# A change to a kernel

A Trainium2 kernel in raw Bass. Each change is traced through the code before it is run; then its result is given, and at the end why.

## The inputs

From the reference program:

~~~python
kernel_name = 'mk_gnn_resnorm_d4_gnn_r8_aa80c3'
~~~

The reference program's inputs, by name, type and shape:

~~~text
x: float32 [256, 768]
src: int32 [4352]
dst: int32 [4352]
edge_type_3: int32 [4352]
edge_type_34: int32 [4352]
L0_gnn_query_embs: float32 [8, 64, 768]
L0_gnn_W_rel1: float32 [3, 768, 768]
L0_gnn_W_root1: float32 [768, 768]
L0_gnn_b1: float32 [768]
L0_gnn_W_rel2: float32 [3, 768, 768]
L0_gnn_W_root2: float32 [768, 768]
L0_gnn_b2: float32 [768]
L0_gnn_Wg: float32 [768, 1536]
L0_gnn_bg: float32 [768]
L0_gnn_Wq: float32 [768, 1536]
L0_gnn_bq: float32 [768]
L1_gnn_W: float32 [768, 768]
L1_gnn_b: float32 [768]
L2_gnn_W1: float32 [3, 768, 768]
L2_gnn_q1: float32 [768, 4]
L2_gnn_k1: float32 [768, 4]
L2_gnn_b1: float32 [768]
L2_gnn_W2: float32 [3, 768, 768]
L2_gnn_q2: float32 [768, 1]
L2_gnn_k2: float32 [768, 1]
L2_gnn_b2: float32 [768]
L3_gnn_W_rel: float32 [34, 768, 768]
L3_gnn_W_root: float32 [768, 768]
L3_gnn_b_rgcn: float32 [768]
L3_gnn_W_gcn: float32 [768, 768]
L3_gnn_b_gcn: float32 [768]
~~~

## The kernel

This version passes the check below. Parts that the changes do not touch are left out, as marked.

~~~python
from contextlib import ExitStack
from itertools import product
import concourse.bass as bass
from concourse import mybir
P = 128
F32 = mybir.dt.float32
F32R = mybir.dt.float32r
BF16 = mybir.dt.bfloat16
I32 = mybir.dt.int32
ALU = mybir.AluOpType
ACT = mybir.ActivationFunctionType
AX = mybir.AxisListType
NODES, FEAT, EDGES = 256, 768, 4352
NT = NODES // P
KC = FEAT // P
EC = EDGES // P
HALF = FEAT // 2
# ... lines 18 to 32 left out
    return 0 if n == 1 else 4
def by_dve(n):
# ... lines 35 to 40 stand in the diff
CAP = 2 * P
THIRD = FEAT // 3
PAIRS34 = R34 // 2
SIDE = P // NT
# ... lines 45 to 49 left out
def build(nc, A):
    with ExitStack() as ctx:
        def sb(name, shape, dt=F32):
            return ctx.enter_context(nc.sbuf_tensor(name, shape, dt))
        def sem(name):
            return ctx.enter_context(nc.semaphore(name))
        PS = ctx.enter_context(nc.psum_tensor("PS", [P, 8, 512], F32))
        at_w = (nc.sbuf_base + 63) // 64 * 64
        W = [sb(f"W{i}", [P, KC, FEAT]) for i in range(2)]
        WR = [nc.alloc_sbuf_tensor_at(f"WR{i}", [P, KC, FEAT], F32R, offset=at_w + i * KC * FEAT * 4) for i in range(2)]
        xN, xT = sb("xN", [P, NT, FEAT]), sb("xT", [P, KC, NODES])
        xTR = nc.alloc_sbuf_tensor_at("xTR", [P, KC, NODES], F32R, offset=at_w + (2 * KC + NT) * FEAT * 4)
        at_h = (nc.sbuf_base + 63) // 64 * 64
        hN, hT = sb("hN", [P, NT, FEAT]), sb("hT", [P, KC, NODES])
        biasN = sb("biasN", [P, 6, FEAT])
# ... lines 65 to 67 left out
        BG = nc.alloc_sbuf_tensor_at("BG", [33, FEAT], F32R, offset=at_h + 1024 * 20)
        ROWS2F = nc.alloc_sbuf_tensor_at("ROWS2F", [33, P], F32, offset=at_h + 1024 * 23)
        ROWS2 = nc.alloc_sbuf_tensor_at("ROWS2", [33, P], F32R, offset=at_h + 1024 * 23 + 512)
        AI = sb("AI", [P, NT, NODES])
# ... lines 72 to 75 left out
        MT = [put(f"MT{i}", [P, KC, NODES], F32, 6 * i) for i in range(2)]
        CNT = put("CNT", [P, R3, NT, NODES], F32, 12)
        NRM = put("NRM", [P, R3, NT, NODES], F32, 18)
# ... lines 79 to 81 left out
        iota1, iotab = sb("iota1", [P, NODES]), sb("iotab", [P, NODES], BF16)
        relid = sb("relid", [P, R34])
        keys = sb("keys", [P, 4, EC], I32)
        keyf = sb("keyf", [P, 4, EC])
        ekey = sb("ekey", [P, 2, EC])
# ... lines 87 to 100 left out
        def view(t, at, n, dt=F32):
# ... lines 102 to 112 left out
        qT = [MT[0], MT[1]]
# ... lines 114 to 121 left out
        E = [put(f"E{i}", [P, EC, NODES], BF16, 72 + 17 * i)[:] for i in range(2)]
# ... lines 123 to 130 left out
        SC = [view(arena, 9216 + 768 * i, 768) for i in range(2)]
        EX = [view(arena, 10752 + 768 * i, 768) for i in range(2)]
        TS = [put(f"T{x}", [P, KC, NODES], F32R, 6 * i) for i, x in enumerate(("hi", "lo"))]
# ... lines 134 to 150 left out
        XS = [nc.alloc_sbuf_tensor_at(f"X{x}", [P, NT, FEAT], F32R, offset=at_h + 6144 * i) for i, x in enumerate(("hi", "lo"))]
        turned = lambda a: a.rearrange("(t p) n -> p t n", t=KC)
        WgT, WqT = A["WgT"], A["WqT"]
        gate_w = [WgT[0:FEAT], WqT[0:FEAT], WqT[FEAT:]]
        stream = [WgT[FEAT:], A["W_root1"]] + [A["W_rel1"][r] for r in range(R3)] + gate_w
        stream += [A["W_root2"]] + [A["W_rel2"][r] for r in range(R3)] + gate_w
        stream += [A["L1_W"]] + [A["W1"][r] for r in range(R3)] + [A["W2"][r] for r in range(R3)] + [A["L3_root"]]
# ... lines 158 to 163 stand in the diff
              [nc.alloc_sbuf_tensor_at(f"Y{x}{b}", [P, HALF], F32R, offset=at_h + 1024 * 12 + 3072 * (b - 1) + 1536 * i)
               for b in range(2, 2 + 3)] for i, x in enumerate(("hi", "lo"))]
        OS = [put(f"OS{j}", [P, 2, NODES], BF16, 22 + j) for j in range(2)]
        OT = [put(f"OT{j}", [P, 2, P], BF16, 107 + 0.5 * j) for j in range(2)]
# ... lines 168 to 181 left out
        slot_tabb = nc.dram_tensor("slot_tabb", (R34 * NODES,), BF16).ap()
        S1L = put("S1L", [P, EC, NODES], BF16, 24)
# ... lines 184 to 191 stand in the diff
        w_used = sem("w_used")
        pool_step, consts = sem("pool_step"), sem("consts")
        bg_hi, bg_ready, half_read = sem("bg_hi"), sem("bg_ready"), sem("half_read")
        dve_step = sem("dve_step")
        sel_ready, s1_ready, e_ready = sem("sel_ready"), sem("s1_ready"), sem("e_ready")
        chunk_ready = sem("chunk_ready")
        cnt_summed, cnt_copied = sem("cnt_summed"), sem("cnt_copied")
# ... lines 199 to 201 left out
        q_done, qg_hi, qg_ready = sem("q_done"), sem("qg_hi"), sem("qg_ready")
# ... lines 203 to 220 left out
        wt_hi, wt_ready, wt_used, ts_ready = sem("wt_hi"), sem("wt_ready"), sem("wt_used"), sem("ts_ready")
        xr_copied, xr_turned, xrT_copied = sem("xr_copied"), sem("xr_turned"), sem("xrT_copied")
        qk_done, qkn_copied = sem("qk_done"), sem("qkn_copied")
        key_spread, score_done, max_ready, exp_done = sem("key_spread"), sem("score_done"), sem("max_ready"), sem("exp_done")
# ... lines 225 to 227 left out
        qkb_in, row_half, qk_made = sem("qkb_in"), sem("row_half"), sem("qk_made")
# ... lines 229 to 239 left out
        msum_done, ms_hi, ms_ready, w_hi, w_lo, y_done, y_hi, y_ready, scat_done, ct_ready = (
            sem(n) for n in ("msum_done", "ms_hi", "ms_ready", "w_hi", "w_lo", "y_done", "y_hi", "y_ready", "scat_done", "ct_ready"))
# ... lines 242 to 249 stand in the diff
            for m, w in enumerate(stream):
                if m in (6, 13):
                    g = m // 13
                    if g == 0:
                        sp.wait_ge(slot_found, EC)
                    else:
                        sp.wait_ge(wl_used, 3 * (R3 + 1))
                    for h in range(2):
                        queries(g, 0, h)
                if m in (9, 16):
                    g = m // 16
                    for u, h in product(range(1, UNITS), range(2)):
                        past = g * STEPS + (u - 1) * UB + (h + 1) * QUADS
# ... lines 263 to 279 stand in the diff
                r, q = divmod(n, 2)
                if n < 4:
                    if q == 0:
                        sp.wait_ge(w_used, FIRST34 - 1 + r)
                else:
                    sp.wait_ge(w_lo, n - 3)
                cols = slice(q * HALF, (q + 1) * HALF)
                sp.dma_start(W[(FIRST34 + r) % 2][:, :, cols], turned(A["L3_rel"][r])[:, :, cols]).then_inc(rel_w_in[r % 2][q], 16)
            m = FIRST34 + R34
            sp.wait_ge(w_lo, 2 * R34 - 2)
            sp.dma_start(W[m % 2][:], turned(A["L3_gcn"])).then_inc(w_in[m % 2], 16)
            for t in range(NT):
                sp.wait_ge(ln_done, 2 * 3 + t + 1)
                sp.dma_start(A["out"][t * P:(t + 1) * P, :], xN[:, t, :]).then_inc(out_done, 16)
            sp.wait_ge(out_done, 16 * NT)
        @block.gpsimd
        def _(pool):
            steps = [0]
            def then(ins):
                steps[0] += 1
                ins.then_inc(pool_step, 1)
                pool.wait_ge(pool_step, steps[0])
# ... lines 302 to 324 left out
            nc.gpsimd.affine_select(out=ident[:], in_=ident[:], compare_op=ALU.not_equal, fill=1.0, base=0,
                                    pattern=[[-1, P]], channel_multiplier=1).then_inc(consts, 1)
            pool.wait_ge(consts, 2)
            pool.wait_ge(bg_hi, 2)
            nc.gpsimd.tensor_tensor(BG[32:33, :], biasN[32:33, 5, :], BG[32:33, :].bitcast(F32), ALU.subtract).then_inc(bg_ready, 1)
            pool.wait_ge(bg_ready, 1)
            pool.wait_ge(w_in[0], 16)
            pool.dma_start(xN[:], A["x"].rearrange("(t p) f -> p t f", p=P)).then_inc(x_in, 16)
            pool.dma_start(xT[:], turned(A["xT"])).then_inc(x_in, 16)
            def third_lo_first(w):
                part = third_turned(WR[(1 + w // 3) % 2], w % 3)
# ... lines 336 to 341 stand in the diff
            pool.dma_start(RELT[:], A["t34"].partition_broadcast(R34)).then_inc(rel_in, 16)
            third_lo_first(2)
            for i, n in enumerate(("b1", "b2", "bq")):
                pool.dma_start(biasT[:, i, :], A[n].rearrange("(t p) -> p t", t=KC), allow_slow_non_contiguous=True).then_inc(relu_bias_in, 16)
# ... lines 346 to 351 left out
            pool.dma_start(qk1[:, :, 0:2 * HEADS1], turned(A["qk1"])).then_inc(small_in, 16)
# ... lines 353 to 358 left out
            def split_piece(g, n):
# ... lines 360 to 362 left out
                if n < 6:
                    q, ks = 0, slice(n // 2 * 2, n // 2 * 2 + 2)
                else:
                    i = (n - 6) // 2
                    q, ks = 1 + i // 6, slice(i % 6, i % 6 + 1)
# ... lines 368 to 398 left out
        def _(pe):
            def weights(m):
                pe.wait_ge(w_in[m % 2], 16 * (m // 2 + 1))
            def keep_busy(count, bank):
                for _ in range(count):
                    pe.matmul(PS[:, bank, 0:NODES], iotab[:, 0:P], iotab[:], start=True, stop=True)
# ... lines 405 to 448 left out
            def counts(n, e, bank=4, S1=S1):
                pe.wait_ge(e_ready, n + 1)
                pe.wait_ge(cnt_copied, n)
                for s in range(NT):
                    for c in range(EC):
                        mm = pe.matmul(PS[:, bank, s * NODES:(s + 1) * NODES], S1[:, c, s * P:(s + 1) * P], E[e][:, c, :],
                                       start=c == 0, stop=c == EC - 1)
                mm.then_inc(cnt_summed, 1)
            def spread_counts(n, cnt, bank=5):
                pe.wait_ge(cnt_copied, n + 1)
                pe.wait_ge(nrm_ready, n)
# ... lines 460 to 476 stand in the diff
                    if not isinstance(n, int) or n * 3 + j > 1:
# ... lines 478 to 484 left out
            def turn_part(j):
                for t in range(NT):
                    for k in (2 * j, 2 * j + 1):
                        bank, at = (6 + t, k) if k < 4 else (5, 2 * t + k - 4)
                        mm = pe.transpose(PS[:, bank, at * P:(at + 1) * P], hT[:, k, t * P:(t + 1) * P], ident[:])
                return mm
            def to_turned(bank, N, ready=None, between=None):
                for t in range(NT):
                    if t and between:
                        between()
                    if ready:
                        ready(t)
                    for k in range(KC):
# ... lines 498 to 513 stand in the diff
                for s in range(NT):
                    mm = pe.matmul(PS[:, 6 + h, s * NODES:(s + 1) * NODES], S1[:, c, s * P:(s + 1) * P], E[1][:, c, :],
# ... lines 516 to 525 stand in the diff
            pe.wait_ge(consts, 2)
            pe.wait_ge(cnt_copied, 2)
# ... lines 528 to 535 stand in the diff
            def first_product(p):
                turn = 0
                T = (TS[0], xTR if p == 0 else TS[1])
# ... lines 539 to 579 left out
            for g in range(2):
                m0 = 1 + 7 * g
                src = xN if g == 0 else hN
# ... lines 583 to 622 left out
                if g:
                    pe.wait_ge(w_used, m0 + 4)
# ... lines 625 to 631 stand in the diff
                def sums(c):
# ... lines 633 to 770 left out
            def rows(n, bank, after_second=None):
                for q in range(3):
# ... lines 773 to 776 left out
                    for t in range(NT):
                        at = 3 * t + q
# ... lines 779 to 789 left out
            to_turned(0, xN, ready=lambda t: pe.wait_ge(ln_done, 2 + t + 1), between=lambda: keep_busy(16, 3)).then_inc(x_turned, 1)
            u0 = 0
            for l, H in enumerate((HEADS1, 1)):
# ... lines 793 to 795 left out
                if l == 0:
# ... lines 797 to 800 left out
                    queries_keys(1)
# ... lines 802 to 812 stand in the diff
                    for r in rs if l == 0 else ():
                        mm = pe.matmul(PS[:, 4 - h % 2 * 2 + r // 2, (r % 2) * NODES:(r % 2 + 1) * NODES],
                                       pick[:, HEADS1 + h:HEADS1 + h + 1].to_broadcast([P, P]),
# ... lines 816 to 821 stand in the diff
                def turn_probs(u):
                    pe.wait_ge(p_ready, u + 1)
                    if u > u0:
                        pe.wait_ge(pt_copied, u)
# ... lines 826 to 838 stand in the diff
                            mm = pe.matmul(PS[:, bank, 0:width], PT[u % 2][:, c, :],
                                           XR[:, c // NT, c % NT, at:at + width], start=c == 0, stop=c == R3 * NT - 1)
                        mm.then_inc(att_sum, 1)
                if l == 0:
                    spread_keys(0, range(R3 - 1))
# ... lines 844 to 847 left out
                    spread_keys(0, (R3 - 1,))
                    turn_queries((R3 - 1,))
# ... lines 850 to 864 stand in the diff
                    for t in range(NT):
                        if t:
                            keep_busy(18, 7)
# ... lines 868 to 870 left out
                                              hN[:, t, k * P:(k + 1) * P], ident[:])
# ... lines 872 to 878 stand in the diff
                            pe.wait_ge(ts_ready if a else ts_hi, 3 * 2 + k // 2 + 1)
                        mm = pe.matmul(PS[:, 2 * t + h, 0:HALF], XTS[a][:, k, t * P:(t + 1) * P], halves[b][:, k, :],
                                       start=a == b == k == 0, stop=a == 1 and k == KC - 1)
                return mm
            def count_pair(p):
                pe.wait_ge(oh_ready, p + 1)
# ... lines 885 to 940 left out
            def last_product():
# ... lines 942 to 944 left out
                pe.wait_ge(w_in[m % 2], 16 * (FIRST34 // 2 + 1))
                natural(0, hT, W[m % 2], ready=sums_ready(2), half_sem=rows_done).then_inc(w_used, 1)
# ... lines 947 to 949 left out
            to_turned(4, xN, ready=lambda t: pe.wait_ge(ln_done, 2 * 2 + t + 1), between=first_counts).then_inc(x_turned, 1)
            overflow = pe.value_load(flag[0:1, 0:1])
            with pe.If(overflow < 1):
                root_half(0, 0)
                count_slots(0)
                root_half(0, 1)
                pe.wait_ge(xs_ready, 1)
                sum_sources(0, 0)
# ... lines 958 to 964 stand in the diff
                        if s == 3 and p + 1 < PAIRS34:
# ... lines 966 to 968 left out
                        if p + 1 < PAIRS34:
# ... lines 970 to 974 left out
                            elif s == 2:
# ... lines 976 to 978 left out
                last_product()
# ... lines 980 to 986 stand in the diff
                spread_counts(R3, A34[0])
                def relation(r, j, nxt=True, last=False):
# ... lines 989 to 991 left out
                    aggregate(r + 2 * R3, xN, N34[j])
# ... lines 993 to 1000 left out
                    pe.sem_inc(w_lo, 2)
# ... lines 1002 to 1011 left out
        def _(act):
# ... lines 1013 to 1054 left out
            for g in range(2):
# ... lines 1056 to 1128 left out
                for j in range(3):
                    act.wait_ge(aq_summed, 3 * g + j + 1)
                    for m in (2 * j, 2 * j + 1):
                        ins = nc.scalar.activation(alphaT[:, m, :], hqT[:, m, :], ACT.Sigmoid, bias=biasT[:, 2, m:m + 1])
# ... lines 1133 to 1155 left out
            def third_hi(w):
# ... lines 1157 to 1162 left out
                nc.scalar.copy(WT[0][w % 2][:], W[m % 2][:, :, q * THIRD:(q + 1) * THIRD]).then_inc(wt_hi, 1)
# ... lines 1164 to 1172 left out
            u0 = 0
            for l, H in enumerate((HEADS1, 1)):
                def rows_out(r):
                    act.wait_ge(wt_used, 3 * (l * R3 + r + 1))
                    nc.scalar.copy(XR[:, r].rearrange("p t f -> p (t f)"),
# ... lines 1178 to 1186 stand in the diff
                            nc.scalar.copy(XT[:, 2, 2:4, :], PS[:, 7, :].rearrange("p (k n) -> p k n", k=2)).then_inc(xrT_act, 1)
                        if w + 2 < 18:
                            third_hi(w + 2)
                        if w == 0:
# ... lines 1191 to 1205 stand in the diff
                        ins = nc.scalar.activation(SC[u % 2][:, r * NODES:(r + 1) * NODES],
                                                   PS[:, 4 - h % 2 * 2 + r // 2, (r % 2) * NODES:(r % 2 + 1) * NODES], ACT.Identity,
                                                   bias=qkN[:, t, r, h:h + 1])
                    if r == R3 - 1:
                        ins.then_inc(score_done, 1)
                def turned_probs(u):
                    act.wait_ge(p_turned, u + 1)
                    nc.scalar.copy(PT[u % 2], PS[:, 6:8, :].rearrange("p b (c n) -> p (b c) n", c=4)[:, 0:R3 * NT, :]
                                   ).then_inc(pt_copied, 1)
                if l == 0:
                    for t in range(NT):
# ... lines 1217 to 1233 stand in the diff
                        for t in range(NT):
                            act.wait_ge(elu_min, NT * i + t + 1)
                            nc.scalar.activation(flat_rows(xT, t)[:, cols], flat_rows(MT[0], t)[:, cols], ACT.Exp).then_inc(elu_exp, 1)
                    act.wait_ge(h_turned, 1)
                    turned_hi(4)
            for h in range(2):
                act.wait_ge(w_in[ROOT_M % 2], 16 * (ROOT_M // 2 + 1))
                nc.scalar.copy(ROOT[h][:], W[ROOT_M % 2][:, :, h * HALF:(h + 1) * HALF]).then_inc(wt_hi, 1)
# ... lines 1242 to 1245 left out
            for i in range(3):
                nc.scalar.copy(XTS[0][:, 2 * i:2 * i + 2, :], PS[:, 4 + i, :].rearrange("p (k n) -> p k n", k=2)).then_inc(ts_hi, 1)
            def weight_hi(w):
                if w >= 2 * R34:
# ... lines 1250 to 1255 stand in the diff
            def counts_hi(p):
                act.wait_ge(b_done, p + 1)
# ... lines 1258 to 1312 left out
        def _(dve):
            steps = [0]
            def then(ins):
                steps[0] += 1
                ins.then_inc(dve_step, 1)
                dve.wait_ge(dve_step, steps[0])
            V = nc.vector
            def onehot(out, key):
                for c in range(EC):
                    ins = V.tensor_scalar(out[:, c, :], iotab[:], key[:, c:c + 1], None, ALU.is_equal)
                return ins
            then(V.memset(eps[:], 1e-5))
            dve.wait_ge(keys_in, 64)
            then(V.tensor_copy(keyf[:], keys[:]))
            then(V.tensor_scalar(keyf[:, 0:2, :], keyf[:, 0:2, :], 1.0, None, ALU.add))
            dve.wait_ge(consts, 1)
            then(V.scalar_tensor_tensor(out=ekey[:, 0, :], in0=keyf[:, 2, :], scalar=1.5, in1=keyf[:, 1, :], op0=ALU.is_lt, op1=ALU.mult))
            then(V.tensor_scalar(ekey[:, 1, :], keyf[:, 2, :], STEP - 1.0, 1.0, ALU.mult, ALU.add))
            for c in range(EC):
                V.tensor_scalar(S1[:, c, :], iotab[:], keyf[:, 0, c:c + 1], None, ALU.is_equal)
                V.tensor_scalar(E[1][:, c, :], iotab[:], ekey[:, 0, c:c + 1], ekey[:, 1, c:c + 1], ALU.is_equal, ALU.mult
# ... lines 1334 to 1340 stand in the diff
                low, high = (CNT[:, 0], CNT[:, 1]) if h == 0 else (NRM[:, 1], NRM[:, 2])
                then(V.tensor_scalar(NRM[:, 0], both, STEP / 4, 1.0 / STEP, ALU.subtract, ALU.mult))
# ... lines 1343 to 1348 stand in the diff
                dve.wait_ge(deg_spread, n + 1)
                then(V.tensor_scalar(RC[:, 0, :], PS[:, 7, n % 2 * NODES:(n % 2 + 1) * NODES], 1.0, None, ALU.max))
                then(V.reciprocal(RC[:, 1, :], RC[:, 0, :]))
                V.tensor_tensor(NRM[:, n], CNT[:, n], RC[:, 1, :].unsqueeze(1).to_broadcast([P, NT, NODES]), ALU.mult
                                ).then_inc(nrm_ready, 1)
            def query_lo(t):
                for j, h in product(range(2), range(2)):
                    dve.wait_ge(qg_hi, 4 * t + 2 * j + h + 1)
                    V.tensor_tensor(query_rows(1, t, j, h), query_sums(t, j, h), query_rows(0, t, j, h).bitcast(F32),
                                    ALU.subtract).then_inc(qg_ready, 1)
            def sums_lo_first(r):
                for j in range(3):
                    dve.wait_ge(mt_hi, 3 * r + j + 1)
                    V.tensor_tensor(TS[1][:, 2 * j:2 * j + 2, :], PS[:, 6 + j % 2, :].rearrange("p (k n) -> p k n", k=2),
                                    TS[0][:, 2 * j:2 * j + 2, :].bitcast(F32), ALU.subtract).then_inc(mt_copied, 1)
# ... lines 1364 to 1381 left out
            for s in range(NT):
                ins = V.tensor_tensor(AI[:, s, s * P:(s + 1) * P], AI[:, s, s * P:(s + 1) * P], ident[:], ALU.add)
# ... lines 1384 to 1403 left out
            for t in range(NT):
                ins = V.tensor_tensor_scan(INCL[:, t * P:(t + 1) * P], ones[0:R34, 0:1].to_broadcast([R34, P]),
                                           PRES[:, t * P:(t + 1) * P], 0.0, ALU.mult, ALU.add)
            then(ins)
            for t in range(NT):
                side = slice(t * P, (t + 1) * P)
                ins = V.scalar_tensor_tensor(out=SLOT1[:, side], in0=INCL[:, side], scalar=float(t * SIDE), in1=PRES[:, side],
# ... lines 1411 to 1533 left out
            def normalise_first():
                for t in range(NT):
                    ins = V.bn_aggr(mv[:, t, :], stats[:, t, :, :])
# ... lines 1537 to 1557 left out
            def gcn_out(n, bias):
# ... lines 1559 to 1561 left out
                for t in range(NT):
                    for h in range(2):
# ... lines 1564 to 1570 left out
                        ins = V.bn_stats(stats[:, t, h, :], xv)
                    then(ins)
                    normalise_tile(2 * n, t)
            def pair_onehots(p, j):
                if p and j == 0:
                    dve.wait_ge(c_done, p)
                for e in range(2):
                    key = KS[:, 4 * p + 2 * j + e, :]
                    V.tensor_scalar(OS[j][:, e, :], iotab[:], key[:, 0:1], None, ALU.is_equal)
                    ins = V.tensor_scalar(OT[j][:, e, :], iotab[:, 0:P], key[:, 1:2], None, ALU.is_equal)
                if j == 1:
                    ins.then_inc(oh_ready, 1)
# ... lines 1583 to 1590 stand in the diff
            def third_lo(w):
                n, q = divmod(w, 3)
                dve.wait_ge(wt_hi, w + 1)
                V.tensor_tensor(WT[1][w % 2][:], W[n % 2][:, :, q * THIRD:(q + 1) * THIRD], WT[0][w % 2][:].bitcast(F32),
                                ALU.subtract).then_inc(wt_ready, 1)
                if q == 2:
                    dve.wait_ge(wt_ready, w + 1)
                    dve.sem_inc(w_used, 1)
            def rows_lo_turned(l):
                for i in range(3):
                    dve.wait_ge(ts_hi, 3 * l + i + 1)
                    V.tensor_tensor(TS[1][:, 2 * i:2 * i + 2, :], PS[:, 4 * l + i, :].rearrange("p (k n) -> p k n", k=2),
                                    TS[0][:, 2 * i:2 * i + 2, :].bitcast(F32), ALU.subtract).then_inc(ts_ready, 1)
# ... lines 1604 to 1608 left out
            u0 = 0
            for l, (H, bias) in enumerate(((HEADS1, 2), (1, 3))):
# ... lines 1611 to 1615 left out
                for x in [2, 3, 4, 5, 6, "r0", 7, 8, "r1", 9, "r2"]:
# ... lines 1617 to 1631 left out
                    if l == 1:
                        for t in range(NT):
# ... lines 1634 to 1636 left out
                            else:
# ... lines 1638 to 1641 left out
                                row = PS[:, 0:3, :].rearrange("p b n -> p (b n)")[:, t * FEAT:(t + 1) * FEAT]
                            for c in range(2):
                                n = 4 * r + 2 * t + c
                                if n >= 4:
# ... lines 1646 to 1653 stand in the diff
                    V.tensor_copy(qkN[:, :, 0:R3 - 1, :], turned_queries[:, :, 0:R3 - 1, :]).then_inc(qkn_copied, 1)
                    dve.wait_ge(qk_done, 3)
# ... lines 1656 to 1666 stand in the diff
                    h, t = divmod(u, NT)
                    cols = slice(h * (FEAT // H), (h + 1) * (FEAT // H))
                    dve.wait_ge(att_sum, u + 1)
                    V.scalar_tensor_tensor(out=hN[:, t, cols], in0=PS[:, u % 2, 0:FEAT // H], scalar=zinv[:, u:u + 1],
                                           in1=biasN[:, bias, cols], op0=ALU.mult, op1=ALU.add).then_inc(evicted, 1)
                def elu_start(t, i, cols):
                    dve.wait_ge(evicted, 2 * H - 2 + (t + 1) * i)
                    V.tensor_scalar(flat_rows(MT[0], t)[:, cols], hN[:, t, cols], 0.0, None, ALU.min).then_inc(elu_min, 1)
                    then(V.tensor_scalar(hN[:, t, cols], hN[:, t, cols], 0.0, -1.0, ALU.max, ALU.add))
# ... lines 1676 to 1685 stand in the diff
                                           zsum[:, c:c + 1]).then_inc(p_ready, 1)
                    dve.wait_ge(p_ready, u + 1)
# ... lines 1688 to 1693 stand in the diff
                    for t in range(NT):
                        elu_end(t, 0, early_cols)
                    for t in range(NT):
                        head_out(2 * H - 2 + t)
# ... lines 1698 to 1703 stand in the diff
                    for t in range(NT):
                        for part in range(2):
                            dve.wait_ge(att_sum, u0 + 2 * t + part + 1)
                            xv = xN[:, t, part * HALF:(part + 1) * HALF]
                            then(V.scalar_tensor_tensor(out=xv, in0=PS[:, 2 * t + part, 0:HALF], scalar=zinv[:, t:t + 1], in1=xv,
                                                        op0=ALU.mult, op1=ALU.add))
                            ins = V.bn_stats(stats[:, t, part, :], xv)
# ... lines 1711 to 1742 left out
            def rows_lo(w):
                p, s = divmod(w, 4)
                dve.wait_ge(y_hi, w + 1)
                V.scalar_tensor_tensor(out=YS[1][w % YBUFS][:], in0=PS[:, 4 + s % 2, 0:HALF], scalar=rcs[:, p % 2, s // 2:s // 2 + 1],
                                       in1=YS[0][w % YBUFS][:].bitcast(F32), op0=ALU.mult, op1=ALU.subtract).then_inc(y_ready, 1)
# ... lines 1748 to 1750 left out
            def onehot34(r, rel, buf):
# ... lines 1752 to 1754 left out
                onehot(E[buf], ekey[:, buf, :]).then_inc(e_ready, 1)
            def normalise34(r, j):
# ... lines 1757 to 1760 left out
                dve.wait_ge(rc_step, r * 2 + 2)
# ... lines 1762 to 1768 stand in the diff
                dve.wait_ge(enc_done, 1)
                dve.wait_ge(bias_scaled, 1)
                for t in range(NT):
                    V.scalar_tensor_tensor(out=hN[:, t, :].rearrange("p (h f) -> p h f", h=2), in0=PS[:, 2 * t:2 * t + 2, 0:HALF],
                                           scalar=dinv[:, t:t + 1], in1=BR[:, t, :].rearrange("p (h f) -> p h f", h=2),
                                           op0=ALU.mult, op1=ALU.add).then_inc(gcn_scaled, 1)
# ... lines 1775 to 1779 left out
            with dve.If(overflow < 1):
                dve.wait_ge(xs_hi, 1)
                V.tensor_tensor(XS[1][:], xN[:], XS[0][:].bitcast(F32), ALU.subtract).then_inc(xs_ready, 1)
# ... lines 1783 to 1790 left out
                for p in range(PAIRS34):
                    for s in range(4):
# ... lines 1793 to 1811 left out
                        elif s == 2 and p + 2 < PAIRS34:
                            pair_onehots(p + 2, 0)
                rows_lo(2 * R34 - 1)
# ... lines 1815 to 1821 stand in the diff
                    for j in range(2):
                        onehot34(i * 2 + (j + 1), bass.ds(i * 2 + (j + 1), 1), j)
                        normalise34(i * 2 + j, j)
                onehot34(R34 - 1, slice(R34 - 1, R34), 0)
# ... lines 1826 to 1864 left out
~~~

## The check

Each version is built for the chip and then run in the instruction-level simulator with its race detector on. The run must end, and the outputs must be finite and agree with the reference within bounds. A version can fail by a data race, a semaphore race, a deadlock, NaN or inf, wrong values, a read of memory that it has not written, or a refusal by the build. The simulator fills memory that was never written with NaN and refuses most reads of bytes that still belong to an earlier tile. The race detector takes semaphore waits and drains, with what follows from them, as order. Queue order serves between TensorE's matmuls and transposes, except in the row-tile case below; on another engine it does not order a compute instruction's write after an earlier compute instruction's read, whatever the distance. It also counts as data races, when nothing orders them, two engines on one PSUM bank and 32-partition quadrant, reads included; two matmuls from different row tiles of one tiling mode into one bank and quadrant; and two Pool instructions in which different Q7 cores both read or both write the same 16 partitions, the cores being counted from each operand's start partition. A wait on an engine's compute instruction covers its earlier compute instructions. Most reads of SBUF or PSUM bytes last written under another tensor's name are refused, padding included.

## Change 1, to the kernel above

~~~diff
--- before.py
+++ after.py
@@ -35,6 +35,7 @@
     return n - (n + 1) // 4
 def by_pool(n):
     return (n + 1) // 4
+FIRST_KS = (range(2), range(2, KC))
 R3, R34 = 3, 34
 HEADS1 = 4
 SLOPE, MASKED = 0.2, 1e30
@@ -158,6 +159,8 @@
         FIRST34 = len(stream)
         LOOP34 = (R34 - 2) // 2
         ROOT, ROOT_M, XTS = (WS[0][2], WS[1][2]), FIRST34 - 1, (MS[0][1], MS[1][1])
+        ROOTL = [nc.alloc_sbuf_tensor_at(f"ROOTL{h}", [P, KC, HALF], F32R, offset=at_h + 12288 + 9216 * h) for h in range(2)]
+        root_done = sem("root_done")
         BB = put("BB", [P, NT * NODES], F32R, 12)
         CT = [put(f"CT{j}", [P, NODES], F32R, 14 + j) for j in range(2)]
         YS = [[put(f"Y{x}{b}", [P, HALF], F32R, 16 + 3 * b + 1.5 * i) for b in range(2)] +
@@ -184,8 +187,8 @@
         A34 = [CNT[:, i] for i in range(2)]
         N34 = [NRM[:, i] for i in range(2)]
         keys_in, x_in, bg_in, small_in, out_done = (sem(n) for n in ("keys_in", "x_in", "bg_in", "small_in", "out_done"))
-        q_in = [sem("q_in0"), sem("q_in1")]
-        first_in = [sem("first_in0"), sem("first_in1")]
+        q_in, third_in = sem("q_in"), sem("third_in")
+        first_in = [sem(f"first_in{j}") for j in range(2)]
         w_in = [sem("w_in0"), sem("w_in1")]
         rel_w_in = [[sem(f"rel_w_in{j}{q}") for q in range(2)] for j in range(2)]
         qd_in = [sem("qd_in0"), sem("qd_in1")]
@@ -242,8 +245,6 @@
         block = ctx.enter_context(nc.Block())
         @block.sync
         def _(sp):
-            for i, n in enumerate(("src", "dst", "t3", "t34")):
-                sp.dma_start(keys[:, i, :], A[n].rearrange("(p c) -> p c", c=EC)).then_inc(keys_in, 16)
             def queries(g, u, h):
                 for j in range(4):
                     sp.dma_start(QD[h][HQ * j:HQ * j + HQ, :], A["qU"][u, HQ * h:HQ * h + HQ]).then_inc(qd_in[h], 16)
@@ -263,17 +264,25 @@
                         sp.wait_ge(prod_done, by_dve(past))
                         sp.wait_ge(pool_prod, by_pool(past))
                         queries(g, u, h)
-                if m < 2:
-                    sp.dma_start(qT[m][:], turned(A["qT"])[:, :, m * NODES:(m + 1) * NODES]).then_inc(q_in[m], 16)
+                if m == 1:
+                    sp.dma_start(qT[1][:], turned(A["qT"])[:, :, NODES:2 * NODES]).then_inc(q_in, 16)
+                elif m == 0:
+                    for j, ks in enumerate(FIRST_KS):
+                        ks = slice(ks[0], ks[-1] + 1)
+                        sp.dma_start(qT[0][:, ks, :], turned(A["qT"])[:, ks, 0:NODES]).then_inc(first_in[j], 16)
+                        sp.dma_start(W[0][:, ks, 0:THIRD], turned(w)[:, ks, 0:THIRD]).then_inc(first_in[j], 16)
+                        if j == 0:
+                            for i, n in enumerate(("src", "dst", "t3", "t34")):
+                                sp.dma_start(keys[:, i, :], A[n].rearrange("(p c) -> p c", c=EC)).then_inc(keys_in, 16)
                 elif m in (3, 4, 5, 6):
                     sp.wait_ge(wr_used, 3 * (m - 2))
                     sp.sem_inc(w_used, 1)
                 else:
                     sp.wait_ge(w_used, m - 1)
                 if m == 0:
-                    for q in range(3):
+                    for q in range(1, 3):
                         cols = slice(q * THIRD, (q + 1) * THIRD)
-                        sp.dma_start(W[0][:, :, cols], turned(w)[:, :, cols]).then_inc(w_in[0] if q == 2 else first_in[q], 16)
+                        sp.dma_start(W[0][:, :, cols], turned(w)[:, :, cols]).then_inc(w_in[0] if q == 2 else third_in, 16)
                 else:
                     sp.dma_start(W[m % 2][:], turned(w)).then_inc(w_in[m % 2], 16)
             for n in range(2 * R34):
@@ -336,6 +345,7 @@
                 pool.wait_ge(wr_hi, w + 1)
                 nc.gpsimd.tensor_tensor(part, third_turned(W[(1 + w // 3) % 2], w % 3), WH[(w + 1) % 3][:].bitcast(F32),
                                         ALU.subtract).then_inc(wr_ready, 1)
+            pool.wait_ge(cnt_copied, 2)
             third_lo_first(0)
             third_lo_first(1)
             pool.wait_ge(cnt_summed, R3)
@@ -460,17 +470,22 @@
                 for s in range(NT):
                     mm = pe.matmul(PS[:, bank, 0:NODES], ones[:], cnt[:, s, :], start=s == 0, stop=s == NT - 1)
                 mm.then_inc(deg_spread, 1)
-            def natural3(T, Wm, bank=0, first=False, last=False, tiles=range(NT), thirds=range(3), ready=None):
+            def natural3(T, Wm, bank=0, opens=(), last=False, tiles=range(NT), thirds=range(3), ks=range(KC), ready=None):
                 for t in tiles:
                     for q in thirds:
                         at = 3 * t + q
                         out = PS[:, bank + at // 2, (at % 2) * THIRD:(at % 2 + 1) * THIRD]
-                        for k in range(KC):
+                        for k in ks:
                             if ready and at == 0 and k % 2 == 0:
                                 ready(k // 2)
                             mm = pe.matmul(out, T[:, k, t * P:(t + 1) * P], Wm[:, k, q * THIRD:(q + 1) * THIRD],
-                                           start=first and k == 0 and at % 2 == 0,
+                                           start=k == 0 and at in opens,
                                            stop=last and k == KC - 1 and at % 2 == 1, skip_group_check=True)
+                return mm
+            def bias_rows(bank, opens):
+                for b, at, f, n in ((0, 0, 0, 512), (1, 0, 512, 256), (1, 256, 0, 256), (2, 0, 256, 512)):
+                    mm = pe.matmul(PS[:, bank + b, at:at + n], ROWS2[:], BG[:, f:f + n], start=opens and at == 0,
+                                   stop=not opens and (b, at) != (1, 0), skip_group_check=True)
                 return mm
             def aggregate(n, x, nrm):
                 for j in range(3):
@@ -498,16 +513,18 @@
                         mm = pe.transpose(PS[:, bank + k // 2, (k % 2) * NODES + t * P:(k % 2) * NODES + (t + 1) * P],
                                           N[:, t, k * P:(k + 1) * P], ident[:])
                 return mm
+            pe.wait_ge(consts, 1)
+            keep_busy(16, 7)
+            for j, ks in enumerate(FIRST_KS):
+                pe.wait_ge(first_in[j], 32)
+                natural3(qT[0], W[0], opens=(0, 3), thirds=[0], ks=ks)
+            pe.wait_ge(third_in, 16)
+            natural3(qT[0], W[0], opens=(4,), thirds=[1])
+            pe.wait_ge(w_in[0], 16)
+            natural3(qT[0], W[0], thirds=[2])
             pe.wait_ge(bg_ready, 1)
-            for u in range(2):
-                for bank, at, f, n in ((0, 0, 0, 512), (1, 0, 512, 256), (1, 256, 0, 256), (2, 0, 256, 512)):
-                    pe.matmul(PS[:, 3 * u + bank, at:at + n], ROWS2[:], BG[:, f:f + n], start=at == 0, stop=False,
-                              skip_group_check=True)
-            pe.wait_ge(q_in[0], 16)
-            for q in range(3):
-                pe.wait_ge(w_in[0] if q == 2 else first_in[q], 16)
-                mm = natural3(qT[0], W[0], last=True, thirds=[q])
-            mm.then_inc(q_done, 1)
+            bias_rows(0, False)
+            bias_rows(3, True).then_inc(q_done, 1)
             for c in range(EC):
                 h, i = divmod(c, EHALF)
                 pe.wait_ge(chunk_ready, c + 1)
@@ -516,10 +533,11 @@
                                    start=i == 0 and s == 0, stop=i == EHALF - 1 and s == NT - 1, skip_group_check=True)
                 if i == EHALF - 1:
                     mm.then_inc(cnt_summed, 1)
-            pe.wait_ge(e_ready, R3)
             pe.wait_ge(half_read, 1)
             for s in range(NT):
                 for c in range(EC):
+                    if s == 0:
+                        pe.wait_ge(chunk_ready, EC + c + 1)
                     mm = pe.matmul(PS[:, 6, s * NODES:(s + 1) * NODES], S1[:, c, s * P:(s + 1) * P], E[0][:, c, :],
                                    start=c == 0, stop=c == EC - 1)
             mm.then_inc(cnt_summed, 1)
@@ -528,8 +546,8 @@
             for s in range(NT):
                 mm = pe.matmul(PS[:, 7, :], ones[:], CNT[:, 0:2, s, :], start=s == 0, stop=s == NT - 1)
             mm.then_inc(deg_spread, 2)
-            pe.wait_ge(q_in[1], 16)
-            natural3(qT[1], W[0], bank=3, last=True, tiles=[0])
+            pe.wait_ge(q_in, 16)
+            natural3(qT[1], W[0], bank=3, tiles=[0])
             spread_counts(2, CNT[:, 2], bank=7)
             natural3(qT[1], W[0], bank=3, last=True, tiles=[1]).then_inc(w_used, 1)
             pe.wait_ge(qg_ready, 4)
@@ -625,7 +643,7 @@
                 weights(m0 + 4)
                 if g == 0:
                     pe.wait_ge(slot_found, EC)
-                natural3(hT, W[(m0 + 4) % 2], bank=3, first=True, last=True,
+                natural3(hT, W[(m0 + 4) % 2], bank=3, opens=(0, 2, 4), last=True,
                          ready=lambda j: pe.wait_ge(relu_done, 3 * g + j + 1)).then_inc(w_used, 1)
                 if g == 0:
                     sort_edges()
@@ -802,11 +820,10 @@
                     turn_rows(2, (0, 1))
                 else:
                     rows(R3 + 2, 0)
-                    keep_busy(18, 7)
                 if l == 0:
                     pe.wait_ge(qkr_copied, 1)
                 else:
-                    pe.wait_ge(qk_made, 2 * R3 * NT)
+                    pe.wait_ge(qk_made, 2 * (R3 - 1) * NT)
                 def spread_keys(h, rs=range(R3)):
                     if h >= 2:
                         pe.wait_ge(score_done, u0 + 2 * h - 2)
@@ -816,6 +833,10 @@
                                        qkR[:, r * NODES:(r + 1) * NODES], start=True, stop=True)
                     for c in range(R3 * NT if l == 1 else 0):
                         r, s = divmod(c, NT)
+                        if c == 4:
+                            mm.then_inc(key_spread, 1)
+                            keep_busy(8, 7)
+                            pe.wait_ge(qk_made, 2 * R3 * NT)
                         mm = pe.matmul(PS[:, 4 - h % 2 * 2 + c // 4, (c % 4) * P:(c % 4 + 1) * P],
                                        qkN[:, s, r, H + h:H + h + 1].to_broadcast([P, P]), ident[:], start=True, stop=True)
                     mm.then_inc(key_spread, 1)
@@ -826,13 +847,13 @@
                     for c in range(R3 * NT):
                         mm = pe.transpose(PS[:, 6 + c // 4, (c % 4) * P:(c % 4 + 1) * P], EX[u % 2][:, c * P:(c + 1) * P], ident[:])
                     mm.then_inc(p_turned, 1)
-                def weighted_sum(u):
+                def weighted_sum(u, parts=None):
                     h, t = divmod(u - u0, NT)
                     pe.wait_ge(pt_copied, u + 1)
                     if l == 0 and u >= 2:
                         pe.wait_ge(evicted, u - 1)
                     width = min(FEAT // H, HALF)
-                    for part in range(FEAT // H // width):
+                    for part in range(FEAT // H // width) if parts is None else parts:
                         at = h * (FEAT // H) + part * width
                         bank = u % 2 if l == 0 else 2 * t + part
                         for c in range(R3 * NT):
@@ -850,15 +871,22 @@
                     spread_keys(1)
                 else:
                     spread_keys(0)
-                keep_busy(30 if l == 0 else 52, 7)
-                for i in range(2 * H):
-                    if i == 2 * HEADS1 - 2:
-                        weighted_sum(u0 + i - 1)
-                    turn_probs(u0 + i)
-                    if i % 2 == 0 and i // 2 + 2 < H:
-                        spread_keys(i // 2 + 2)
-                    if i and i != 2 * HEADS1 - 2:
-                        weighted_sum(u0 + i - 1)
+                keep_busy(30 if l == 0 else 40, 7)
+                if l == 0:
+                    for i in range(2 * H):
+                        if i == 2 * H - 2:
+                            weighted_sum(u0 + i - 1)
+                        turn_probs(u0 + i)
+                        if i % 2 == 0 and i // 2 + 2 < H:
+                            spread_keys(i // 2 + 2)
+                        if i and i != 2 * H - 2:
+                            weighted_sum(u0 + i - 1)
+                else:
+                    turn_probs(u0)
+                    keep_busy(8, 5)
+                    weighted_sum(u0, (0,))
+                    turn_probs(u0 + 1)
+                    weighted_sum(u0, (1,))
                 weighted_sum(u0 + 2 * H - 1)
                 u0 += 2 * H
                 if l == 0:
@@ -872,7 +900,7 @@
                     mm.then_inc(h_turned, 1)
             def root_half(t, h):
                 pe.wait_ge(wt_ready, 3 * 2 * R3 + h + 1)
-                halves = (ROOT[h], WR[ROOT_M % 2][:, :, h * HALF:(h + 1) * HALF])
+                halves = (ROOT[h], ROOTL[h])
                 for a, b in ((0, 0), (0, 1), (1, 0)):
                     for k in range(KC):
                         if t == h == 0 and b == 0 and k % 2 == 0:
@@ -958,7 +986,7 @@
                 root_half(1, 0)
                 sum_sources(0, 1)
                 sum_sources(0, 2)
-                root_half(1, 1).then_inc(w_used, 1)
+                root_half(1, 1).then_inc(root_done, 1)
                 for p in range(PAIRS34):
                     for s in range(4):
                         half_product(p, s)
@@ -980,7 +1008,7 @@
             with pe.Else():
                 for t, h in product(range(NT), range(2)):
                     mm = root_half(t, h)
-                mm.then_inc(w_used, 1)
+                mm.then_inc(root_done, 1)
                 pe.wait_ge(bb_ready, 1)
                 pe.wait_ge(s1_ready, 1)
                 counts(R3, 1, S1=S1L)
@@ -1178,9 +1206,7 @@
                                    PS[:, 3 * (r % 2):3 * (r % 2) + 3, :].rearrange("p b n -> p (b n)")).then_inc(xr_copied, 1)
                 for r in range(R3):
                     for w in range(9 * l + 3 * r, 9 * l + 3 * r + 3):
-                        if w == 9 * l + 8:
-                            if l == 1:
-                                act.wait_ge(qk_made, 2 * R3 * NT)
+                        if w == 8:
                             rows_out(2)
                         if w == 8:
                             act.wait_ge(xr_turned, 8)
@@ -1191,15 +1217,11 @@
                             nc.scalar.activation(first_exp[:], eps[:], ACT.Exp)
                     if r < R3 - 1:
                         rows_out(r)
-                if l == 1:
-                    act.wait_ge(qk_made, 2 * R3 * NT)
                 def scores(u, rs=range(R3)):
                     h, t = divmod(u - u0, NT)
                     if l == 0:
-                        act.wait_ge(key_spread, h + 1 if h == 0 and R3 - 1 not in rs else h + 2)
-                        act.wait_ge(qkn_copied, 2 if R3 - 1 in rs else 1)
-                    else:
-                        act.wait_ge(key_spread, HEADS1 + 2)
+                        act.wait_ge(key_spread, h + 1 if h == 0 and 2 not in rs else h + 2)
+                        act.wait_ge(qkn_copied, 2 if 2 in rs else 1)
                     if u >= 2:
                         act.wait_ge(exp_done, u - 1)
                     for r in rs:
@@ -1217,17 +1239,24 @@
                         scores(t, range(R3 - 1))
                     scores(0, (R3 - 1,))
                 else:
-                    scores(u0)
+                    for part, rs in enumerate((range(R3 - 1), (R3 - 1,))):
+                        act.wait_ge(key_spread, HEADS1 + part + 2)
+                        for t in range(NT):
+                            scores(u0 + t, rs)
+                    rows_out(2)
                 for u in range(u0, u0 + 2 * H):
-                    if u + 1 < u0 + 2 * H:
+                    if l == 0 and u + 1 < u0 + 2 * H:
                         scores(u + 1, (R3 - 1,) if u == 0 else range(R3))
                     act.wait_ge(max_ready, u + 1)
                     if u >= 2:
                         act.wait_ge(p_turned, u - 1)
                     nc.scalar.activation(EX[u % 2], SC[u % 2], ACT.Exp, bias=nmax[:, u % 8:u % 8 + 1], scale=-1.0).then_inc(exp_done, 1)
-                    if u > u0:
+                    if l == 1:
+                        turned_probs(u)
+                    elif u:
                         turned_probs(u - 1)
-                turned_probs(u0 + 2 * H - 1)
+                if l == 0:
+                    turned_probs(2 * H - 1)
                 u0 += 2 * H
                 if l == 0:
                     for i, cols in enumerate((early_cols, late_cols)):
@@ -1250,6 +1279,8 @@
                     return
                 r, q = divmod(w, 2)
                 act.wait_ge(rel_w_in[r % 2][q], 16 * (r // 2 + 1))
+                if w == 2:
+                    act.wait_ge(root_done, 1)
                 if w >= 3:
                     act.wait_ge(y_done, w - 2)
                 nc.scalar.copy(WS[0][w % 3][:], W[(FIRST34 + r) % 2][:, :, q * HALF:(q + 1) * HALF]).then_inc(w_hi, 1)
@@ -1334,7 +1365,10 @@
                                 ).then_inc(chunk_ready, 1)
             dve.wait_ge(chunk_ready, EC)
             then(V.scalar_tensor_tensor(out=ekey[:, 0, :], in0=keyf[:, 2, :], scalar=2.0, in1=keyf[:, 1, :], op0=ALU.is_equal, op1=ALU.mult))
-            onehot(E[0], ekey[:, 0, :]).then_inc(e_ready, R3)
+            def onehot_part(lo, hi):
+                for c in range(lo, hi):
+                    V.tensor_scalar(E[0][:, c, :], iotab[:], ekey[:, 0, c:c + 1], None, ALU.is_equal).then_inc(chunk_ready, 1)
+            onehot_part(0, 20)
             for h in range(2):
                 dve.wait_ge(cnt_summed, h + 1)
                 both = PS[:, 6 + h, :].rearrange("p (s n) -> p s n", s=NT)
@@ -1343,6 +1377,9 @@
                 then(V.tensor_scalar(high, NRM[:, 0], ROUND, ROUND, ALU.add, ALU.subtract))
                 then(V.scalar_tensor_tensor(out=low, in0=high, scalar=-STEP, in1=both, op0=ALU.mult, op1=ALU.add))
                 dve.sem_inc(half_read, 1)
+                if h == 0:
+                    onehot_part(20, EC)
+            dve.sem_inc(e_ready, R3)
             V.tensor_tensor(CNT[:, 0], CNT[:, 0], NRM[:, 1], ALU.add).then_inc(cnt_copied, 1)
             V.tensor_tensor(CNT[:, 1], CNT[:, 1], NRM[:, 2], ALU.add).then_inc(cnt_copied, 1)
             def normalise_counts(n):
@@ -1583,8 +1620,10 @@
             def root_lo(h):
                 dve.wait_ge(wt_hi, 3 * 2 * R3 + h + 1)
                 cols = slice(h * HALF, (h + 1) * HALF)
-                V.tensor_tensor(WR[ROOT_M % 2][:, :, cols], W[ROOT_M % 2][:, :, cols], ROOT[h][:].bitcast(F32), ALU.subtract
-                                ).then_inc(wt_ready, 1)
+                V.tensor_tensor(ROOTL[h][:], W[ROOT_M % 2][:, :, cols], ROOT[h][:].bitcast(F32), ALU.subtract).then_inc(wt_ready, 1)
+                if h == 1:
+                    dve.wait_ge(wt_ready, 3 * 2 * R3 + 2)
+                    dve.sem_inc(w_used, 1)
             normalise_first()
             middle_sums(1)
             gcn_out(1, 1)
@@ -1646,8 +1685,6 @@
                                     dve.wait_ge(qk_made, n - 3)
                                 V.tensor_tensor_reduce(SEEN[n % 4], row, QKC[:, c, :], 1.0, 0.0, ALU.mult, ALU.add,
                                                        qkN[:, t, r, c:c + 1]).then_inc(qk_made, 1)
-                    if r == 1 and l == 1:
-                        then(V.tensor_tensor(xN[:], xN[:], biasN[:, bias, :].unsqueeze(1).to_broadcast([P, NT, FEAT]), ALU.add))
                 if l == 0:
                     turned_queries = PS[:, 1, 0:NT * R3 * 2 * H].rearrange("p (t r h) -> p t r h", t=NT, r=R3)
                     dve.wait_ge(rows_turned, 1)
@@ -1656,11 +1693,12 @@
                     V.tensor_scalar(qkR[:, 2 * NODES:], PS[:, 2, 0:NODES], -1.0, None, ALU.mult).then_inc(qkr_copied, 1)
                     dve.wait_ge(rows_turned, 2)
                     V.tensor_copy(qkN[:, :, R3 - 1, :], turned_queries[:, :, R3 - 1, :]).then_inc(qkn_copied, 1)
-                def row_max(u):
-                    c = u % 8
+                def sloped(u):
                     dve.wait_ge(score_done, u + 1)
                     then(V.scalar_tensor_tensor(out=SC[u % 2], in0=SC[u % 2], scalar=SLOPE, in1=SC[u % 2],
                                                 op0=ALU.mult, op1=ALU.min))
+                def row_max(u):
+                    c = u % 8
                     V.tensor_tensor_reduce(SC[u % 2], NM[:, (u - u0) % NT, :], SC[u % 2], 1.0, 3e38, ALU.add, ALU.min,
                                            nmax[:, c:c + 1]).then_inc(max_ready, 1)
                 def head_out(u):
@@ -1676,10 +1714,13 @@
                 def elu_end(t, i, cols):
                     dve.wait_ge(elu_exp, NT * i + t + 1)
                     return V.tensor_tensor(hN[:, t, cols], hN[:, t, cols], flat_rows(xT, t)[:, cols], ALU.add)
+                sloped(u0)
                 row_max(u0)
                 for u in range(u0, u0 + 2 * H):
                     if u + 1 < u0 + 2 * H:
-                        row_max(u + 1)
+                        sloped(u + 1)
+                        if l == 0:
+                            row_max(u + 1)
                     dve.wait_ge(exp_done, u + 1)
                     c = u % 8
                     V.tensor_tensor_reduce(EX[u % 2], EX[u % 2], CN[:, (u - u0) % NT, :], 1.0, 1e-16, ALU.mult, ALU.add,
@@ -1688,6 +1729,8 @@
                     then(V.reciprocal(zinv[:, c:c + 1], zsum[:, c:c + 1]))
                     if l == 0 and u >= 2:
                         head_out(u - 2)
+                    elif l == 1 and u == u0:
+                        row_max(u + 1)
                 if l == 0:
                     for t in range(NT):
                         elu_start(t, 0, early_cols)
@@ -1698,6 +1741,7 @@
                         elu_start(t, 1, late_cols)
                         elu_end(t, 1, late_cols).then_inc(att_done, 1)
                 else:
+                    then(V.tensor_tensor(xN[:], xN[:], biasN[:, bias, :].unsqueeze(1).to_broadcast([P, NT, FEAT]), ALU.add))
                     dve.wait_ge(wt_used, 3 * 2 * R3)
                     for j in range(2):
                         pair_onehots(0, j)
@@ -1762,7 +1806,7 @@
                 dve.wait_ge(agg_done, (r + (2 * R3 - 1)) * 3)
                 V.tensor_tensor(N34[j], A34[j], RC[:, 1, :].unsqueeze(1).to_broadcast([P, NT, NODES]), ALU.mult).then_inc(nrm_ready, 1)
             def last_rows():
-                dve.wait_ge(w_used, FIRST34)
+                dve.wait_ge(root_done, 1)
                 for t in range(NT):
                     ins = V.tensor_scalar(BR[:, t, :], biasN[:, 4, :], dinv[:, t:t + 1], None, ALU.mult)
                 ins.then_inc(bias_scaled, 1)
@@ -1815,7 +1859,7 @@
                 last_rows()
             steps[0] = before
             with dve.Else():
-                dve.wait_ge(w_used, FIRST34)
+                dve.wait_ge(root_done, 1)
                 onehot(S1L[:], keyf[:, 0, :]).then_inc(s1_ready, 1)
                 onehot34(0, slice(0, 1), 1)
                 with dve.Fori(0, LOOP34) as i:
~~~

### Trace

1. The diff, in order.
 - `FIRST_KS` splits k into 0-1 and 2-5.
 - `ROOTL0`, `ROOTL1`: F32R `[P, KC, HALF]` at `at_h + 12288 + 9216 * h`; new semaphore `root_done`.
 - `q_in` and `third_in` replace entries of two lists.
 - SP: key DMAs move behind the first split chunk; `first_in[j]` gets two DMAs each.
 - Pool: `wait_ge(cnt_copied, 2)` before `third_lo_first(0)`.
 - PE: `natural3` takes `opens` and `ks`; new `bias_rows`; products first, bias after; `keep_busy(16, 7)`.
 - PE and DVE: third one-hot counted by `chunk_ready`, in parts 0-19 and 20-33.
 - Attention layer l = 1: scores in two parts, `key_spread` raised twice, `rows_out(2)` later, `row_max` split, the xN bias add moved, `keep_busy(8, 5)`.
 - Root: the low part goes to `ROOTL[h]`; `root_done` replaces `w_used` after the product; DVE raises `w_used` early; `last_rows` waits on `root_done`.

2. First loads. `first_in[0]` gets 16 from qT and 16 from W, and PE waits for 32, the full count of both. `third_in` 16 and `w_in[0]` 16 each come from one DMA. m = 1 waits for nothing, as before. No partial count is accepted.

3. PSUM bits of the first product. Third 0: at = 0 goes to bank 0 columns 0-255 and at = 3 to bank 1 columns 256-511, both with start. Third 1: at = 1 finds bank 0 bits clear and overwrites; at = 4 starts bank 2. Third 2: at = 2 (bank 1) and at = 5 (bank 2) overwrite. `bias_rows(0, False)` has no start, so it adds over all 1536 columns. `bias_rows(3, True)` starts banks 3, 4, 5 at column 0; (1, 256) finds clear bits. Does dropping `last` on tile 0 of qT[1] leave bank 3 unusable? The Trainium skill's PSUM page says the last flag has no observable effect; the sum is unchanged.

4. Warm-up. `keep_busy` reads `iotab` after `consts` 1, the same count the DVE takes before its `iotab` reads. Bank 7 has no reader yet.

5. Could Pool's new wait close a cycle? `cnt_copied` 2 needs `cnt_summed` 2, from PE, which needs `bg_ready` (raised by Pool earlier) and `chunk_ready`. Nothing printed on that path needs `wr_ready`. It is acyclic.

6. `chunk_ready`. EC = 4352 / 128 = 34. The first loop gives 34, part one reaches 54, and part two 68. PE at c = 0 waits for 35, at c = 20 for 55, at c = 33 for 68. Part two follows DVE's `half_read` increment, and PE's wait for `half_read` 1 comes before. DVE at h = 0 needs only `cnt_summed` 1, from the earlier loop. `e_ready` keeps its base of 3. Closed.

7. Layer l = 1 scores. `key_spread` ends l = 0 at 5 (two for h = 0, one for each of h = 1, 2, 3). At c == 4 it becomes 6, at the end 7; ACT waits for `HEADS1 + part + 2` = 6, then 7. PE waits `qk_made` 8 (r = 0, 1) for c = 0..3 in bank 4, then 12 for c = 4, 5 in bank 5. ACT reads bank 4 while PE is in banks 7 and 5. `rows_out(2)` reads banks 0-2 after `key_spread` 7, which follows `qk_made` 12, so DVE's row reads there are over.

8. Does `keep_busy(8, 5)` meet ACT's read of bank 5? It comes after `turn_probs(u0)`, whose `p_ready` 9 follows `exp_done` 9, an ACT instruction issued after all four score parts. A wait on it covers them. ACT's `turned_probs(8)` waits `p_turned` 9, and DVE's `row_max(9)` comes after `p_ready` 9: no cycle. `att_sum` order is still (0,0), (0,1), (1,0), (1,1). XR[2] is written before `pt_copied` 9 on ACT, so the sums find it.

9. Who owns the bytes of `ROOTL`? From `at_h`: `hN` is 2 × 768 × 4 = 6144 bytes, `hT` 6 × 256 × 4 = 6144, so `biasN` starts at 12288 and holds six rows of 3072, up to 30720. One `ROOTL` is 6 × 384 × 4 = 9216 bytes. `ROOTL0` is 12288-21504, that is `biasN` rows 0, 1, 2. `ROOTL1` is 21504-30720, rows 3, 4, 5.

10. Are rows 3-5 dead by then? Row 3 (bias = 3) is used in the xN add, waited for through `dve_step`, before the attention finishes. Row 5 feeds BG at the start. Row 4 lies at 24576-27648. `last_rows` reads it:
 `V.tensor_scalar(BR[:, t, :], biasN[:, 4, :], dinv[:, t:t + 1], None, ALU.mult)`.
 The existing `YS` overlays run to 12288 + 9216 + 3072 = 24576, stopping exactly where row 4 begins, which agrees with row 4 being live.

11. Order of the two. `root_lo(1)` writes all of `ROOTL1` and raises `wt_ready`; PE's `root_half` waits on `wt_ready` and multiplies; the last `root_half` raises `root_done`. `last_rows` starts with `dve.wait_ge(root_done, 1)`, so its read of `biasN[:, 4]` always comes after the write of `ROOTL1`. Could a DMA reload row 4 between? The lines that load `biasN` are left out. However, `last_rows` shows no DMA wait between `root_done` and the read, and no printed hunk adds a reload held back by `root_done`. The old code put the low part in `WR`, so row 4 stayed intact. The bytes read are therefore last written under the name `ROOTL1`.

12. Remaining root places. ACT's copy at w == 2 waits `root_done`, so `WS[0][2]`, the buffer of `ROOT[0]`, is free. DVE raises `w_used` after both low parts are done, by `wt_ready`, so `W[ROOT_M % 2]` can be refilled: ACT's high copies are covered by `wt_hi`. These hold.

13. Weighing. The new semaphore counts and bank reuse close. The overlay of `ROOTL1` on `biasN` row 4 does not: on every schedule with no overflow, `last_rows` meets bytes of another tensor, which the check refuses before any output value is compared. The forecast is a refused read of another tensor's data.

Verdict before the run: it reads memory that it has not written, or goes out of bounds (chance of passing: 6 in 100).

### Result

The version read memory that it had not written, or went out of bounds.

~~~text
RuntimeError: Attempt to read data for sbuf tensor biasN (id: 15) accessed memory that's potentially conflicting with
  - ROOTL1_105 (line 162, 
~~~

## Trying a fix

Steps 9 to 11 found it: the refused `biasN` read at `ROOTL1` fits `last_rows` reading row 4. A repair must keep `ROOTL[1]` off row 4; its old home in `WR` is known free, provided only that half's refill waits for `root_done`.

~~~diff
--- before.py
+++ after.py
@@ -160,5 +160,5 @@
         LOOP34 = (R34 - 2) // 2
         ROOT, ROOT_M, XTS = (WS[0][2], WS[1][2]), FIRST34 - 1, (MS[0][1], MS[1][1])
-        ROOTL = [nc.alloc_sbuf_tensor_at(f"ROOTL{h}", [P, KC, HALF], F32R, offset=at_h + 12288 + 9216 * h) for h in range(2)]
+        ROOTL = [nc.alloc_sbuf_tensor_at("ROOTL0", [P, KC, HALF], F32R, offset=at_h + 12288)[:], WR[ROOT_M % 2][:, :, HALF:FEAT]]
         root_done = sem("root_done")
         BB = put("BB", [P, NT * NODES], F32R, 12)
@@ -291,4 +291,6 @@
                     if q == 0:
                         sp.wait_ge(w_used, FIRST34 - 1 + r)
+                    elif r == 1:
+                        sp.wait_ge(root_done, 1)
                 else:
                     sp.wait_ge(w_lo, n - 3)
~~~

`ROOTL0` ends at 21504, so rows 3 to 5 stay intact. The refill of columns 0 to 383 of `W[0]` still starts on the early `w_used`; the other half waits for `root_done`, after PE's last read of the low part. That product and what PE issues ahead of it need no relation weight that SP loads after this wait, so no cycle appears. What remains is a left-out user of `w_used` or of the rows under `ROOTL0`, or another fault hidden by the first. Chance of passing: 77 in 100.

The patched version read memory that it had not written, or went out of bounds.

~~~text
RuntimeError: Attempt to read data for sbuf tensor biasN (id: 15) accessed memory that's potentially conflicting with
  - ROOTL0_104 (line 162, 
~~~

### A second try, on top of the first

The first try's patch fell short: `ROOTL1` no longer exists, and the same refusal of a `biasN` read now names `ROOTL0_104`, line 162; the message is cut there. `ROOTL0` covers 12288 to 21504 from `at_h`, so rows 0, 1, 2. Row 4, at 24576, lies outside it, so another row is still read later. The printed `YS` overlays tell which: buffers 2 to 4 start at 12288 + 3072 * (b - 1), the lowest at 15360, and end at 24576. They leave out row 0 as well as rows 4 and 5, so a left-out late read of row 0 is likely. Rows 1, 2 and 3 have their last printed uses in `gcn_out(1, 1)`, `head_out` and the xN add. A repair must keep `ROOTL0` inside those three rows, whose 9216 bytes are exactly its size.

~~~diff
--- before.py
+++ after.py
@@ -160,5 +160,5 @@
         LOOP34 = (R34 - 2) // 2
         ROOT, ROOT_M, XTS = (WS[0][2], WS[1][2]), FIRST34 - 1, (MS[0][1], MS[1][1])
-        ROOTL = [nc.alloc_sbuf_tensor_at("ROOTL0", [P, KC, HALF], F32R, offset=at_h + 12288)[:], WR[ROOT_M % 2][:, :, HALF:FEAT]]
+        ROOTL = [nc.alloc_sbuf_tensor_at("ROOTL0", [P, KC, HALF], F32R, offset=at_h + 15360)[:], WR[ROOT_M % 2][:, :, HALF:FEAT]]
         root_done = sem("root_done")
         BB = put("BB", [P, NT * NODES], F32R, 12)
~~~

15360 + 9216 = 24576, so `ROOTL0` takes rows 1 to 3 and leaves rows 0, 4 and 5 whole. The xN add reads row 3 before the DVE writes `ROOTL0`. The `YS` buffers on those bytes are filled after `y_done`, raised behind PE's root product in queue order. What weighs against it is a left-out use of `w_used` as the end of the root product, or a late read of rows 1 to 3 in the overflow branch. Chance of passing: 80 in 100.

The patched version passed the check.

The run confirms that with `ROOTL0` on rows 1 to 3 and `ROOTL[1]` in `WR` no refused read is left; it was not run on a chip. This cures the overlap with rows that are still read, but no run tested the SP wait alone. A run takes only one branch of `overflow < 1`, so it does not test for late reads in the other. It gives up the early refill of columns 384 to 767 of `W[0]`. The late read of row 0 was a guess at left-out lines. Neither "must keep" is strict: other free bytes, or a saved copy of the row, would also serve.

## Why change 1 failed

The deciding rule is the check's refusal of a read of bytes last written under another tensor's name. It was broken twice. `ROOTL1` covered row 4, which `last_rows` reads after `root_done`. `ROOTL0` began at row 0, and the second run showed that a `biasN` read also meets its bytes; moving the start up by one row of 3072 bytes ended the refusal, so that read lies in row 0. Its instruction is not printed.

Before the change the low part lay in `WR`, and the `YS` overlays on `biasN` stayed within rows 1 to 3. The low part in `WR` was in turn protected by `w_used`, which PE raised only after the root product. The half that returned there needs the same order, now given by SP's wait for `root_done`.

A chip would be harmed too: by the code, the low part of a weight really replaces the bias bytes that enter `BR`. That was not run.

The trace in hindsight. The forecast was right. Steps 9 to 11 decided it for row 4: the byte spans put `ROOTL1` over that row, and the wait on `root_done` puts the read after the write. Step 11 rested partly on left-out lines when it ruled out a reload; the message, which finds `ROOTL1` in conflict with a `biasN` read, supports that. The trace asked only whether rows 3 to 5 were dead and left out the same question for rows 0 to 2, where the second fault lay. The start of the `YS` overlays at 15360 was the printed hint. The patched version keeps the changed counters and bank use of steps 2 to 8, so those doubts close as far as the simulator goes.

To carry over. When a new buffer is laid at a fixed offset over an older tensor, compute which rows of that tensor it covers in bytes, and look for a read of any such row that is not ordered before the new buffer's write and has no rewrite of the old tensor's bytes in between.
